# A change to a kernel

A Trainium2 kernel in raw Bass. Each change is traced through the code before it is run; then its result is given, and at the end why.

## The inputs

The reference program's inputs, by name, type and shape:

~~~text
L0_attn_query: float32 [1, 2048, 128]
L0_attn_gain: float32 []
L0_attn_w_q: float32 [128, 128]
L0_attn_w_k: float32 [128, 128]
L0_attn_w_v: float32 [128, 128]
L0_attn_w_o: float32 [128, 128]
L0_ffn_W_r: float32 [128, 128]
L0_ffn_W_k: float32 [128, 128]
L0_ffn_W_v: float32 [128, 128]
L0_ffn_mu_r: float32 [128]
L0_ffn_mu_k: float32 [128]
L1_attn_W1: float32 [128, 128]
L1_attn_b1: float32 [128]
L1_attn_W2: float32 [128, 16]
L1_attn_b2: float32 [16]
L1_attn_W3: float32 [128, 16]
L1_attn_b3: float32 [16]
L1_attn_Wl1: float32 [128, 128]
L1_attn_bl1: float32 [128]
L1_attn_Wl2: float32 [128, 128]
L1_attn_bl2: float32 [128]
L1_attn_Wf1: float32 [256, 128]
L1_attn_bf1: float32 [128]
L1_attn_Wf2: float32 [128, 128]
L1_attn_bf2: float32 [128]
L1_attn_state_init: float32 [1, 128, 16]
L1_attn_A: float32 [128, 16]
L1_ffn_w1_w: float32 [512, 128]
L1_ffn_w1_s: float32 [512]
L1_ffn_w2_w: float32 [512, 128]
L1_ffn_w2_s: float32 [512]
L1_ffn_h1_w: float32 [512, 512]
L1_ffn_h1_s: float32 [512]
L1_ffn_h2_w: float32 [512, 512]
L1_ffn_h2_s: float32 [512]
L1_ffn_w3_w: float32 [128, 512]
L1_ffn_w3_s: float32 [128]
~~~

## The kernel

This version passes the check below. Parts that the changes do not touch are left out, as marked.

~~~python
from contextlib import ExitStack
import numpy as np
import concourse.bass as bass
from concourse import mybir
F32 = mybir.dt.float32
F32R = mybir.dt.float32r
ALU = mybir.AluOpType
ACT = mybir.ActivationFunctionType
AX = mybir.AxisListType
P = 128
CH = 512
HEADS = 16
HD = P // HEADS
NS = 16
GN = 2
NG = NS // GN
EPS_MP = 1e-4
EPS_LN = 1e-5
LN_EXP = "natural_log_exp_and_others"
MU_R, MU_K, BL1, BL2, BF1, BF2, B1, S3, S1, S2, SH1, SH2, B23 = 0, 1, 2, 3, 4, 5, 6, 7, 8, 12, 16, 20, 24
A_COL = 25
GAIN_COL = A_COL + NS
NSMALL = GAIN_COL + 1
def build(nc, t, out):
    x_d = t["x"]
    out_d = out.rearrange("a (n p) c -> (a p) n c", p=P)
    T = x_d.shape[1]
    NCH = T // CH
    NT = T // P
    TPC = CH // P
    HID = t["w_mlp"].shape[2]
    KH = HID // P
    res_gain = 1.0 + 0.5 / np.sqrt(0.5)
    out_gain = 0.5 / np.sqrt(0.5)
    ctx = ExitStack()
    with ctx:
        def sb(name, shape, dt=F32):
            return ctx.enter_context(nc.sbuf_tensor(name, shape, dt))
        def sem(name):
            return ctx.enter_context(nc.semaphore(name))
        ps = ctx.enter_context(nc.psum_tensor("ps", [P, 8, CH], F32))
        ident = sb("ident", [P, P])
        ones = sb("ones", [P, P])
        centre = sb("centre", [P, P])
        centre_r = sb("centre_r", [P, P], F32R)
        ones_n = sb("ones_n", [32, P])
        res_centre = sb("res_centre", [P, P])
        mask = sb("mask", [P, P])
        vec = sb("vec", [P, NSMALL])
        amat, gain = vec[:, A_COL:A_COL + NS], vec[:, GAIN_COL:GAIN_COL + 1]
        mu1 = sb("mu1", [P, 2])
        wa = sb("wa", [P, 4, P])
        wss = sb("wss", [P, 4])
        wnorm = sb("wnorm", [P, 4])
        wqk = sb("wqk", [P, 2, 2 * P], F32R)
        woT = sb("woT", [P, P])
        sm = sb("sm", [P, P])
        smax = sb("smax", [P, 1])
        ssum = sb("ssum", [P, 1])
# ... lines 60 to 68 left out
        w1 = sb("w1", [P, 7, 2, P], F32R)
# ... lines 70 to 77 left out
        NFILL = (nfill + 3) // 4
        LOW_SPANS = ((0, 4), (4, 8), (8, 11))
        NLOW = len(LOW_SPANS)
        DVE_LOWS = 8
# ... lines 82 to 90 left out
        def sb_and_f32(name, width):
            at = -(-nc.sbuf_base // 32) * 32
            rounded = sb(name, [P, 2, width], F32R)
            return rounded, nc.alloc_sbuf_tensor_at(name + "_f32", [P, 2, width], F32, offset=at)
        tr, t_f32 = sb_and_f32("tr", T)
        lr, l_f32 = sb_and_f32("lr", T)
        x1r, x1_f32 = sb_and_f32("x1r", T + 2)
        xr = sb("xr", [P, 2, T], F32R)
        bx1, bs1, bs2, bs3, bx2, bxt, bdl = [sb(n, [P, T]) for n in ("bx1", "bs1", "bs2", "bs3", "bx2", "bxt", "bdl")]
        q_sb = bx1[:, :].rearrange("p (n c) -> p n c", c=P)
        k_sb = bxt[:, :].rearrange("p (n c) -> p n c", c=P)
        sq = bdl[:, :].rearrange("p (n c) -> p n c", c=CH)
        w1raw = bdl[:, T // 2:T // 2 + 7 * P].rearrange("p (w c) -> p w c", c=P)
        FILL = T // HID
        slot = [xr[:, :, :].rearrange("p s (k n) -> p s k n", k=KH),
                x1r[:, :, 2:].rearrange("p s (k n) -> p s k n", k=KH),
                tr[:, :, :].rearrange("p s (k n) -> p s k n", k=KH)]
        vbuf = [b.rearrange("p (k n) -> p k n", k=GN)
                for b in (bx1[:, :], bx2[:, :], x1_f32[:, 0, 2:], x1_f32[:, 1, 2:], bs1[:, :],
                          bs2[:, :], bs3[:, :])]
        NB = len(vbuf)
        zmax = t_f32[:, 1, 0:2 * CH]
        products = l_f32[0:32, 0, :]
        magnitudes = l_f32[:, 1, :]
        D_BANK = (6, 7, 4, 5)
        delta_ps = ps[:, 6:8, :]
        hbuf = [b[:, :].rearrange("p (k n) -> p k n", k=KH) for b in (bs1, bs2)]
        low_max = sb("low_max", [P, NLOW])
        low_any = sb("low_any", [P, 1])
        ld_x = [sem(f"ld_x{c}") for c in range(NCH)]
        ld_f = [sem(f"ld_f{j}") for j in range(NFILL)]
        ld_wa, ld_vec, ld_w0, ld_w1, ld_h0, stored = [
            sem(n) for n in ("ld_wa", "ld_vec", "ld_w0", "ld_w1", "ld_h0", "stored")]
        pads, ident_ok, mask_ok, consts = [sem(n) for n in ("pads", "ident_ok", "mask_ok", "consts")]
        wnorm_ok, wo_step, ws_ok, wT_mm, wqk_hi, wqk_lo, woT_ok = [
            sem(n) for n in ("wnorm_ok", "wo_step", "ws_ok", "wT_mm", "wqk_hi",
# ... lines 127 to 131 left out
        fill_hi0, fill_hi, fill_lo, fill_lo_dve, state_mask = [
            sem(n) for n in ("fill_hi0", "fill_hi", "fill_lo", "fill_lo_dve", "state_mask")]
        x_hi, x_lo, qk_mm, sq_ok, k_ok, ss_ok, nrm_ok, nrm_step, qn_ok = [
            sem(n) for n in ("x_hi", "x_lo", "qk_mm", "sq_ok", "k_ok", "ss_ok", "nrm_ok", "nrm_step", "qn_ok")]
        sc_mm, sm_ok, smax_ok, exp_ok, srec_ok, prob_ok, u_mm, u_ok, m_mm, mix_ok = [
            sem(n) for n in ("sc_mm", "sm_ok", "smax_ok", "exp_ok", "srec_ok", "prob_ok", "u_mm", "u_ok", "m_mm",
                             "mix_ok")]
        y1_mm, y1_sq, y1_var, y1_ln, y1_rs, x1_ok, x1_hi = [
            sem(n) for n in ("y1_mm", "y1_sq", "y1_var", "y1_ln", "y1_rs", "x1_ok", "x1_hi")]
        rk_mm, th_ok, relu_ok, k2_ok, k2_hi, v_mm, p_ok, y2_ok, y2_mm, y2_sq, y2_var, y2_ln, y2_rs = [
            sem(n) for n in ("rk_mm", "th_ok", "relu_ok", "k2_ok", "k2_hi", "v_mm", "p_ok", "y2_ok", "y2_mm", "y2_sq",
                             "y2_var", "y2_ln", "y2_rs")]
        x2_ok, x2_hi, l1_mm, l1_ok, l1_hi, l2_mm, l2_ok, l2_hi = [
            sem(n) for n in ("x2_ok", "x2_hi", "l1_mm", "l1_ok", "l1_hi", "l2_mm", "l2_ok", "l2_hi")]
        f1_mm, f1_ok, f1_hi, xt_mm, xt_ok, xt_hi, d_mm, d_min, d_exp, d_ln, d_ok, d_ps = [
            sem(n) for n in ("f1_mm", "f1_ok", "f1_hi", "xt_mm", "xt_ok", "xt_hi", "d_mm", "d_min", "d_exp", "d_ln",
                             "d_ok", "d_ps")]
        c_mm, c_full, c_hi, c_lo, b_ok, bc_ok, bc_mm, w_ok, o2_ok = [
            sem(n) for n in ("c_mm", "c_full", "c_hi", "c_lo", "b_ok", "bc_ok", "bc_mm", "w_ok", "o2_ok")]
        e_t, e_v, e_zp, e_vp, e_da, e_ch, e_half, e_p, e_add, e_add_last, e_sum = [
            sem(n) for n in ("e_t", "e_v_dve", "e_z_pool", "e_v_pool", "e_da", "e_ch", "e_half", "e_p", "e_add",
                             "e_add_last", "e_sum")]
        y3_sq, y3_cp, y3_var, y3_ln, y3_rs, x3_ok, x3_hi = [
            sem(n) for n in ("y3_sq", "y3_copy", "y3_var", "y3_ln", "y3_rs", "x3_ok", "x3_hi")]
        low_ok, low_mm, low_flag = [sem(n) for n in ("low_ok", "low_mm", "low_flag")]
        x1_lo, k2_lo, x2_lo, l1_lo, l2_lo, f1_lo, xt_lo, x3_lo = [
            sem(n) for n in ("x1_lo", "k2_lo", "x2_lo", "l1_lo", "l2_lo", "f1_lo", "xt_lo", "x3_lo")]
        mlp_mm, m_act, m_full, m_hi, m_lo_p, m_lo_v = [
# ... lines 160 to 162 left out
        def cs(c):
            return slice(c * CH, (c + 1) * CH)
        def full(b):
            return b.bitcast(F32)
        def mm3(dst, w, xs, start=True, stop=True):
            nc.tensor.matmul(dst, w[0], xs[0], start=start, stop=False)
            nc.tensor.matmul(dst, w[0], xs[1], start=False, stop=False)
            return nc.tensor.matmul(dst, w[1], xs[0], start=False, stop=stop)
        def pair(w, *i):
            return w[(slice(None), *i, 0)], w[(slice(None), *i, 1)]
        def parts(b, c, shift=0):
            s = slice(c * CH + shift, (c + 1) * CH + shift)
            return b[:, 0, s], b[:, 1, s]
        def wait_split(eng, lo_sem, c):
            eng.wait_ge(lo_sem, c + 1)
        def v_on_pool(e, j):
            return e % 4 != 0 and 2 < e < NE - 1 and j == 1
        def v_by_dve(last):
            return sum(not v_on_pool(e, j) for e in range(last + 1) for j in range(GN))
        SOFTPLUS_TOP = 30.0
        def group_states(e):
            return [(e % NG) * GN + j for j in range(GN)]
        def pair_tokens(e):
            i = e // NG
            return slice(2 * i * CH, 2 * (i + 1) * CH)
        NE = NG * NCH // 2
        POOL_ADDS = tuple(e for e in range(NE - 1) if e % 2 == 0 or e > NG)
        def adds_up_to(e):
            return sum(a <= e for a in POOL_ADDS)
        NORM_GROUPS = ((0, NCH), (NCH, NCH + 2), (NCH + 2, 2 * NCH))
        def fill_span(j):
            return j * FILL, min((j + 1) * FILL, nfill)
        PAIR = 6 * KH
        RING_BANKS = (6, 7, 0, 1, 2, 3)
        RING = len(RING_BANKS)
        OUT_BANK = 4
        VAR_BANK = (0, 1, 4, 5)
        FLAG_BANK = 7
        def ring(b):
            return ps[:, RING_BANKS[b % RING], :]
        def mtile(i, stage, k, o):
            return PAIR * i + (2 * stage + k) * KH + o
        def mbank(i, stage, k, o):
            if stage == 0:
                return (PAIR + 2 * KH) * i + 2 * (k * KH + o)
            return (PAIR + 2 * KH) * i + 4 * KH + (2 * (stage - 1) + k) * KH + o
        def low_on_dve(n):
            return n % PAIR >= 2 * KH and n % 2 == 1
        def wait_low(eng, n):
            on_dve = sum(low_on_dve(j) for j in range(n + 1))
            eng.wait_ge(m_lo_p, n + 1 - on_dve)
            if on_dve:
                eng.wait_ge(m_lo_v, on_dve)
        def wait_bank(pe, b):
            if b >= RING:
                i, r = divmod(b - RING, PAIR + 2 * KH)
                if r >= 4 * KH:
                    pe.wait_ge(m_act, PAIR * i + r - 2 * KH + 1)
                elif r % 2:
                    pe.wait_ge(m_full, 2 * KH * i + r // 2 + 1)
                else:
                    pe.wait_ge(m_act, PAIR * i + r // 2 + 1)
        block = ctx.enter_context(nc.Block())
        @block.sync
        def _(sp):
            sp.dma_start(wa[:, :, :], t["w_attn"]).then_inc(ld_wa, 16)
            sp.dma_start(vec[:, :], t["small"]).then_inc(ld_vec, 16)
            for c in range(NCH):
                sp.dma_start(bx2[:, cs(c)], x_d[:, cs(c)]).then_inc(ld_x[c], 16)
            sp.dma_start(h0T[:, :], t["state"]).then_inc(ld_h0, 16)
            for j in range(NFILL):
                f0, f1 = fill_span(j)
                if j == 1:
                    sp.dma_start(w0raw[:, :, :], t["w_ffn"]).then_inc(ld_w0, 16)
                    sp.dma_start(w1raw, t["w_ssm"]).then_inc(ld_w1, 16)
                sp.dma_start(wf_raw[:, f0:f1, :], t["w_mlp"][:, f0:f1, :]).then_inc(ld_f[j], 16)
            with sp.Fori(0, NCH) as c:
                sp.wait_ge(o_ok, c * TPC + TPC + 1)
                sp.dma_start(out_d[:, bass.ts(c, TPC), :],
                             bdl[:, bass.ts(c, CH)].rearrange("p (n c) -> p n c", c=P)).then_inc(stored, 16)
            sp.wait_ge(stored, 16 * NCH)
        @block.gpsimd
        def _(pool):
            g = nc.gpsimd
            g.memset(ident[:, :], 0.0).then_inc(pads, 1)
            g.memset(mask[:, :], 0.0).then_inc(pads, 1)
            pool.wait_ge(pads, 2)
            g.affine_select(out=ident[:, :], in_=ident[:, :], compare_op=ALU.not_equal, fill=1.0, base=0,
                            pattern=[[-1, P]], channel_multiplier=1).then_inc(ident_ok, 1)
            m3 = mask[:, :].rearrange("p (h k) -> p h k", k=HD)
            g.affine_select(out=m3, in_=m3, compare_op=ALU.is_ge, fill=-1e30, base=0,
                            pattern=[[-HD, HEADS], [0, HD]], channel_multiplier=1).then_inc(mask_ok, 1)
            pool.wait_ge(mask_ok, 1)
            g.affine_select(out=m3, in_=m3, compare_op=ALU.is_ge, fill=-1e30, base=HD - 1,
                            pattern=[[HD, HEADS], [0, HD]], channel_multiplier=-1).then_inc(mask_ok, 1)
            pool.wait_ge(mask_ok, 2)
            g.memset(one_state[:, :], 0.0).then_inc(state_mask, 1)
            for j in range(3):
                pool.wait_ge(state_mask, j + 1)
                g.affine_select(out=one_state[:, :], in_=one_state[:, :], compare_op=ALU.not_equal, fill=1.0,
                                base=-32 * j, pattern=[[-1, NS]], channel_multiplier=1).then_inc(state_mask, 1)
            pool.wait_ge(ld_h0, 16)
            pool.wait_ge(state_mask, 4)
            g.tensor_copy(h0hi[:, :], h0T[:, :]).then_inc(h0f_ok, 1)
            pool.wait_ge(h0f_ok, 1)
            g.tensor_copy(h0T[0:64, :], full(h0hi[0:64, :])).then_inc(h0f_ok, 1)
            pool.wait_ge(h0f_ok, 2)
            g.tensor_tensor(h0T[64:96, :], h0T[64:96, :], full(h0hi[64:96, :]), ALU.subtract).then_inc(h0f_ok, 1)
            pool.wait_ge(h0f_ok, 3)
            def fill_low(f):
                g.tensor_tensor(wf[:, f, 1, :], wf_raw[:, f, :], full(wf[:, f, 0, :]), ALU.subtract).then_inc(fill_lo, 1)
            def late_fill_low(f):
                pool.wait_ge(fill_hi, f - 2 * FILL + 2)
                fill_low(f)
            f0, f1 = fill_span(0)
            pool.wait_ge(ld_f[0], 16)
            for f in range(f0, f1):
                g.tensor_copy(wf[:, f, 0, :], wf_raw[:, f, :]).then_inc(fill_hi0, 1)
            pool.wait_ge(fill_hi0, FILL)
            def c_parts(c):
                pool.wait_ge(c_full, c + 1)
                g.tensor_copy(tr[0:96, 0, cs(c)], bs3[0:96, cs(c)]).then_inc(c_hi, 1)
                pool.wait_ge(c_hi, c + 1)
                g.tensor_tensor(tr[32:64, 0, cs(c)], bs3[32:64, cs(c)], full(tr[32:64, 0, cs(c)]),
                                ALU.subtract).then_inc(c_lo, 1)
                pool.wait_ge(c_lo, c + 1)
            def direct(c):
                pool.wait_ge(d_ok, c + 1)
                pool.wait_ge(w_ok, c + 1)
                g.tensor_tensor(bxt[:, cs(c)], bxt[:, cs(c)], bdl[:, cs(c)], ALU.mult).then_inc(o2_ok, 1)
            c_parts(0)
            c_parts(1)
            direct(0)
            direct(1)
            pool.wait_ge(o2_ok, 2)
            c_parts(2)
            c_parts(3)
            direct(2)
            direct(3)
            pool.wait_ge(a_ok, 2)
            pool.wait_ge(xt_mm, NCH)
            on_pool = [(e, j, n) for e in range(NE) for j, n in enumerate(group_states(e)) if v_on_pool(e, j)]
            def z_product(r):
                e, j, n = on_pool[r]
                if r:
                    pool.wait_ge(e_vp, r)
                g.tensor_scalar(zmax, bdl[:, pair_tokens(e)], amax[:, n:n + 1], 0.0, ALU.mult,
                                ALU.add).then_inc(e_zp, 1)
# ... lines 311 to 313 left out
            for e in range(NE):
                if r < len(on_pool) and on_pool[r][0] == e + 2:
                    h, j, n = on_pool[r]
                    pool.wait_ge(e_zp, r + 1)
                    pool.wait_ge(e_t, GN * h + j + 1)
                    g.tensor_tensor(vbuf[h % NB][:, j, :], vbuf[h % NB][:, j, :], zmax, ALU.add).then_inc(e_vp, 1)
                    r += 1
                    if r < len(on_pool):
                        z_product(r)
                if e in POOL_ADDS:
                    pool.wait_ge(e_p, e + 1)
                    b = vbuf[e % NB]
                    g.tensor_tensor(b[:, 0, :], b[:, 0, :], b[:, 1, :], ALU.add).then_inc(e_add, 1)
# ... lines 327 to 340 left out
        def _(act):
# ... lines 342 to 352 left out
            def head_sd(h):
                g0, g1 = NORM_GROUPS[h]
                act.wait_ge(ss_ok, g1)
                a.activation(ss[:, g0:g1], ss[:, g0:g1], ACT.Sqrt, scale=1.0 / HD).then_inc(nrm_ok, 1)
# ... lines 357 to 366 left out
            def state_weights(n0, n1):
                for n in range(n0, n1):
                    a.activation(h0sel[:, n, :], h0T[:, :], ACT.Copy, scale=one_state[:, n:n + 1]).then_inc(h0sel_ok, 1)
# ... lines 370 to 381 left out
            act.wait_ge(ld_w1, 16)
            a.activation(w1[:, :, 0, :], w1raw[:, :, :], ACT.Copy).then_inc(w1_hi, 1)
            state_weights(9, 12)
            act.wait_ge(smax_ok, 1)
            a.activation(prob[:, :], sm[:, :], ACT.Exp, bias=smax[:, :], accum_out=ssum[:, :]).then_inc(exp_ok, 1)
            state_weights(12, 15)
            act.wait_ge(u_mm, 1)
            a.activation(u_sb[:, :], ps[:, 1, 0:P], ACT.Copy).then_inc(u_ok, 1)
            state_weights(15, NS)
            def fill_high(f0, f1):
                act.wait_ge(ld_f[f0 // FILL], 16)
                a.activation(wf[:, f0:f1, 0, :], wf_raw[:, f0:f1, :], ACT.Copy).then_inc(fill_hi, 1)
            fill_high(*fill_span(1))
            def rstds(var_sem, ln_sem, rs_sem, buf, bank, chunks=range(NCH)):
                for c in chunks:
                    act.wait_ge(var_sem, c + 1)
                    a.activation(buf[:, cs(c)], ps[:, bank + c, :], ACT.Ln, bias=eps_ln[:, :]).then_inc(ln_sem, 1)
                    act.wait_ge(ln_sem, c + 1)
                    a.activation(buf[:, cs(c)], buf[:, cs(c)], ACT.Exp, scale=-0.5).then_inc(rs_sem, 1)
            def square_and_norm(mm_sem, sq_sem, var_sem, ln_sem, rs_sem):
                def square(c):
                    act.wait_ge(mm_sem, c + 1)
                    a.activation(bs1[:, cs(c)], ps[:, 4 + c, :], ACT.Square).then_inc(sq_sem, 1)
                square(0)
                for c in range(NCH):
                    if c + 1 < NCH:
                        square(c + 1)
                    rstds(var_sem, ln_sem, rs_sem, bs2, 0, [c])
            square_and_norm(y1_mm, y1_sq, y1_var, y1_ln, y1_rs)
            for c in range(NCH):
                act.wait_ge(rk_mm, c + 1)
                act.wait_ge(y1_var, c + 1)
                a.activation(bs1[:, cs(c)], ps[:, c, :], ACT.Tanh, scale=0.5).then_inc(th_ok, 1)
                a.activation(bs2[:, cs(c)], ps[:, 4 + c, :], ACT.Relu).then_inc(relu_ok, 1)
                act.wait_ge(relu_ok, c + 1)
                a.activation(bs3[:, cs(c)], bs2[:, cs(c)], ACT.Square).then_inc(k2_ok, 1)
                if c < nfill - 2 * FILL:
                    fill_high(2 * FILL + c, 2 * FILL + c + 1)
            act.preload_act_table_set(LN_EXP)
            square_and_norm(y2_mm, y2_sq, y2_var, y2_ln, y2_rs)
            act.preload_act_table(ACT.Tanh)
            for c in range(NCH):
                act.wait_ge(l1_mm, c + 1)
                a.activation(bs1[:, cs(c)], ps[:, 4 + c, :], ACT.Relu, bias=vec[:, BL1:BL1 + 1]).then_inc(l1_ok, 1)
            for c in range(NCH):
                act.wait_ge(l2_mm, c + 1)
                a.activation(bs3[:, cs(c)], ps[:, c, :], ACT.Tanh, bias=vec[:, BL2:BL2 + 1]).then_inc(l2_ok, 1)
            act.preload_act_table_set(LN_EXP)
            for c in range(NCH):
                act.wait_ge(f1_mm, c + 1)
                a.activation(bs1[:, cs(c)], ps[:, 4 + c, :], ACT.Relu, bias=vec[:, BF1:BF1 + 1]).then_inc(f1_ok, 1)
            for c in range(NCH):
                act.wait_ge(xt_mm, c + 1)
                a.activation(bxt[:, cs(c)], ps[:, c, :], ACT.Identity, bias=vec[:, BF2:BF2 + 1]).then_inc(xt_ok, 1)
            def log_part(c, count=1):
                s = slice(c * CH, (c + count) * CH)
                act.wait_ge(d_min, c + count)
                a.activation(bs1[:, s], bs1[:, s], ACT.Exp).then_inc(d_exp, count)
                act.wait_ge(d_exp, c + count)
                a.activation(bs1[:, s], bs1[:, s], ACT.Ln, bias=1.0).then_inc(d_ln, count)
            def c_and_b(c, count=1):
                act.wait_ge(c_mm, c + count)
                s = slice(c * CH, (c + count) * CH)
                a.activation(products[:, s].rearrange("p (k n) -> p k n", n=CH), ps[96:128, c:c + count, :],
                             ACT.Identity, bias=vec[96:128, B23:B23 + 1]).then_inc(b_ok, count)
                a.activation(bs3[0:96, s].rearrange("p (k n) -> p k n", n=CH), ps[0:96, c:c + count, :],
                             ACT.Identity, bias=vec[0:96, B23:B23 + 1]).then_inc(c_full, count)
            def state_t(e):
                if e == 0:
                    act.wait_ge(d_ok, 2)
                if e == 4:
                    act.wait_ge(d_ok, NCH)
                if e == 6:
                    act.wait_ge(c_lo, NCH)
                if e >= NB:
                    act.wait_ge(e_sum, 2 * (e - NB + 1))
                for j, n in enumerate(group_states(e)):
                    a.activation(vbuf[e % NB][:, j, :], bdl[:, pair_tokens(e)], ACT.Exp,
                                 scale=amin[:, n:n + 1]).then_inc(e_t, 1)
            def state_da(e):
                on_pool = (e + 1) * GN - v_by_dve(e)
                act.wait_ge(e_v, v_by_dve(e))
                if on_pool:
                    act.wait_ge(e_vp, on_pool)
                a.activation(vbuf[e % NB][:, :, :], vbuf[e % NB][:, :, :], ACT.Exp, scale=-1.0, bias=1.0).then_inc(e_da, 1)
            def low_magnitude(j):
                f0, f1 = LOW_SPANS[j]
                act.wait_ge(fill_lo_dve, min(f1, DVE_LOWS))
                if f1 > DVE_LOWS:
                    act.wait_ge(fill_lo, f1 - DVE_LOWS)
                if j:
                    act.wait_ge(low_ok, j)
                a.activation(magnitudes[:, 0:(f1 - f0) * HID].rearrange("p (f c) -> p f c", c=HID),
                             full(wf[:, f0:f1, 1, :]), ACT.Abs, accum_out=low_max[:, j:j + 1]).then_inc(low_ok, 1)
            def y3_square(c):
                act.wait_ge(e_sum, 2 * NG * (c // 2 + 1) - 1 + c % 2)
                a.activation(bdl[:, cs(c)], ps[:, 4 + c % 2, :], ACT.Square).then_inc(y3_sq, 1)
            def y3_log(c):
                act.wait_ge(y3_var, c + 1)
                a.activation(bdl[:, cs(c)], ps[:, VAR_BANK[c], :], ACT.Ln, bias=eps_ln[:, :]).then_inc(y3_ln, 1)
            def y3_rstd(c):
                act.wait_ge(y3_ln, c + 1)
                a.activation(bdl[:, cs(c)], bdl[:, cs(c)], ACT.Exp, scale=-0.5).then_inc(y3_rs, 1)
# ... lines 485 to 513 left out
            def norm_sd(i, k):
                act.wait_ge(o_mv, 2 * i + k + 1)
                a.activation(rstd[:, k, :], mv[:, k, :, 1], ACT.Sqrt, scale=1.0 / P, bias=eps_ln[:, :]).then_inc(o_sd, 1)
            act.wait_ge(e_sum, 2 * (NE - 3))
            for i in range(NCH // 2):
                for stage, s in ((0, S1), (1, SH1), (2, SH2)):
# ... lines 520 to 523 left out
                    for k in range(2):
# ... lines 525 to 527 left out
                        for o in range(KH):
# ... lines 529 to 532 left out
                            a.activation(hbuf[k][:, o, :], ring(mbank(i, stage, k, o)),
                                         ACT.Gelu if stage else ACT.Silu,
                                         scale=vec[:, s + o:s + o + 1]).then_inc(m_act, 1)
                    if i > 0 and stage == 0:
                        norm_sd(i - 1, 0)
                        norm_sd(i - 1, 1)
            act.preload_act_table(ACT.Sqrt)
            norm_sd(NCH // 2 - 1, 0)
            norm_sd(NCH // 2 - 1, 1)
        @block.vector
        def _(dve):
            v = nc.vector
            v.memset(ones[:, :], 1.0 / P).then_inc(o_ok, 1)
            dve.wait_ge(o_ok, 1)
            v.memset(ones_n[:, :], 1.0).then_inc(consts, 1)
            v.memset(full(x1r[:, :, 0:2]), 0.0).then_inc(consts, 1)
            v.memset(eps_ln[:, :], EPS_LN).then_inc(consts, 1)
            dve.wait_ge(ident_ok, 1)
            v.tensor_scalar(centre[:, :], ident[:, :], 1.0 / P, None, ALU.subtract).then_inc(consts, 1)
            dve.wait_ge(consts, 4)
            v.tensor_copy(centre_r[:, :], centre[:, :]).then_inc(consts, 1)
            v.tensor_scalar(res_centre[:, :], centre[:, :], float(res_gain), None, ALU.mult).then_inc(consts, 1)
            def x_high(c):
                dve.wait_ge(ld_x[c], 16)
                v.tensor_copy(xr[:, 0, cs(c)], bx2[:, cs(c)]).then_inc(x_hi, 1)
            def x_low(c):
                dve.wait_ge(x_hi, c + 1)
                v.tensor_tensor(xr[:, 1, cs(c)], bx2[:, cs(c)], full(xr[:, 0, cs(c)]), ALU.subtract).then_inc(x_lo, 1)
            dve.wait_ge(wnorm_ok, 5)
            v.tensor_scalar(wnorm[:, :], wnorm[:, :], float(np.sqrt(P) * EPS_MP), None, ALU.add).then_inc(wnorm_ok, 1)
            dve.wait_ge(wnorm_ok, 6)
            v.reciprocal(wnorm[:, :], wnorm[:, :]).then_inc(wnorm_ok, 1)
            dve.wait_ge(wnorm_ok, 7)
            dve.wait_ge(ld_vec, 16)
            v.tensor_scalar(wnorm[:, :], wnorm[:, :], gain, None, ALU.mult).then_inc(wnorm_ok, 1)
            dve.wait_ge(wnorm_ok, 8)
            for i in range(4):
                v.tensor_scalar(wa[:, i, :], wa[:, i, :], wnorm[:, i:i + 1], None, ALU.mult).then_inc(ws_ok, 1)
            v.tensor_scalar(mu1[:, :], vec[:, MU_R:MU_R + 2], -1.0, 1.0, ALU.mult, ALU.add).then_inc(mu1_ok, 1)
            x_high(0)
            x_low(0)
            dve.wait_ge(wqk_hi, 1)
            v.tensor_tensor(wqk[:, 1, :], ps[:, 7, 0:2 * P], full(wqk[:, 0, :]), ALU.subtract).then_inc(wqk_lo, 1)
            for c in range(1, NCH):
                x_high(c)
                x_low(c)
            def centre_output_weights():
                dve.wait_ge(woT_ok, 1)
                v.tensor_reduce(mrow[:, :], woT[:, :], AX.X, ALU.add).then_inc(wo_step, 1)
                dve.wait_ge(wo_step, 1)
                v.tensor_scalar(mrow[:, :], mrow[:, :], 1.0 / P, None, ALU.mult).then_inc(wo_step, 1)
                dve.wait_ge(wo_step, 2)
                v.tensor_scalar(woT[:, :], woT[:, :], mrow[:, :], None, ALU.subtract).then_inc(wo_step, 1)
            def head_norms(h):
                s = slice(*NORM_GROUPS[h])
                dve.wait_ge(nrm_ok, h + 1)
                v.tensor_scalar(ss[:, s], ss[:, s], EPS_MP, None, ALU.add).then_inc(nrm_step, 1)
                dve.wait_ge(nrm_step, 3 * h + 1)
                v.tensor_tensor(qkrec[:, s], ss[:, s, :, 0, :], ss[:, s, :, 1, :], ALU.mult).then_inc(nrm_step, 1)
                dve.wait_ge(nrm_step, 3 * h + 2)
                v.reciprocal(qkrec[:, s], qkrec[:, s]).then_inc(nrm_step, 1)
            def normalise_q(h):
                s = slice(2 * h, 2 * h + 2)
                n = slice(4 * h, 4 * h + 4)
                dve.wait_ge(nrm_step, 3 * max(1, h))
                dve.wait_ge(k_ok, 2 * h + 2)
                qh = ps[:, s, :].rearrange("p b (t w c) -> p (b t) w c", t=2, w=2)[:, :, 0, :]
                r = qkrec[:, s].rearrange("p a b (h e) -> p (a b) h e", e=1).broadcast_to([P, 4, HEADS, HD])
                v.tensor_tensor(q_sb[:, n, :].rearrange("p n (h e) -> p n h e", e=HD),
                                qh.rearrange("p n (h e) -> p n h e", e=HD), r, ALU.mult).then_inc(qn_ok, 1)
            for p in range(2 * NCH):
                dve.wait_ge(sq_ok, p + 1)
# ... lines 605 to 617 left out
            def fill_low(f):
                if f < FILL:
                    dve.wait_ge(fill_hi0, f + 1)
                else:
                    dve.wait_ge(fill_hi, 1)
                v.tensor_tensor(wf[:, f, 1, :], wf_raw[:, f, :], full(wf[:, f, 0, :]),
                                ALU.subtract).then_inc(fill_lo_dve, 1)
# ... lines 625 to 630 left out
            dve.wait_ge(sm_ok, 1)
            v.tensor_reduce(smax[:, :], sm[:, :], AX.X, ALU.max, negate=True).then_inc(smax_ok, 1)
            dve.wait_ge(exp_ok, 1)
            v.reciprocal(srec[:, :], ssum[:, :]).then_inc(srec_ok, 1)
            dve.wait_ge(srec_ok, 1)
            v.tensor_scalar(prob[:, :], prob[:, :], srec[:, :], None, ALU.mult).then_inc(prob_ok, 1)
            dve.wait_ge(m_mm, 1)
            dve.wait_ge(consts, 6)
# ... lines 639 to 642 left out
            dve.wait_ge(mix_ok, 2)
            v.tensor_tensor(mixr[:, 1, :], mix[:, :], full(mixr[:, 0, :]), ALU.subtract).then_inc(mix_ok, 1)
            dve.wait_ge(w0_hi, 1)
            v.tensor_tensor(w0[:, :, 1, :], w0f[:, :, :], full(w0[:, :, 0, :]), ALU.subtract).then_inc(w0_lo, 1)
            dve.wait_ge(w1_hi, 1)
            v.tensor_tensor(w1[:, :, 1, :], w1raw[:, :, :], full(w1[:, :, 0, :]), ALU.subtract).then_inc(w1_lo, 1)
            v.tensor_scalar(amin[:, :], amat[:, :], 0.0, None, ALU.min).then_inc(a_ok, 1)
            v.tensor_scalar(amax[:, :], amat[:, :], 0.0, None, ALU.max).then_inc(a_ok, 1)
            for f in range(2, DVE_LOWS):
                fill_low(f)
            def split(full_sem, hi_sem, lo_sem, full_buf, dst, c):
                hi, lo = dst(c)
                dve.wait_ge(full_sem, c + 1)
                v.tensor_copy(hi, full_buf[:, cs(c)]).then_inc(hi_sem, 1)
                dve.wait_ge(hi_sem, c + 1)
                v.tensor_tensor(lo, full_buf[:, cs(c)], full(hi), ALU.subtract).then_inc(lo_sem, 1)
            for c in range(NCH):
                dve.wait_ge(y1_rs, c + 1)
                v.tensor_tensor(bx1[:, cs(c)], ps[:, 4 + c, :], bs2[:, cs(c)], ALU.mult).then_inc(x1_ok, 1)
                split(x1_ok, x1_hi, x1_lo, bx1, lambda c: parts(x1r, c, 2), c)
            def gate(c):
                dve.wait_ge(v_mm, c + 1)
                dve.wait_ge(th_ok, c + 1)
                v.scalar_tensor_tensor(bs1[:, cs(c)], bs1[:, cs(c)], 1.0, ps[:, c, :], ALU.add,
                                       ALU.mult).then_inc(p_ok, 1)
                dve.wait_ge(p_ok, c + 1)
                wait_split(dve, k2_lo, c)
                v.scalar_tensor_tensor(bs3[:, cs(c)], bs1[:, cs(c)], 0.5, bx1[:, cs(c)], ALU.mult,
                                       ALU.add).then_inc(y2_ok, 1)
            def split_k2(c):
                split(k2_ok, k2_hi, k2_lo, bs3, lambda c: parts(tr, c), c)
            split_k2(0)
            for c in range(1, NCH):
                split_k2(c)
                gate(c - 1)
            gate(NCH - 1)
            for c in range(NCH):
                dve.wait_ge(y2_rs, c + 1)
                v.tensor_tensor(bx2[:, cs(c)], ps[:, 4 + c, :], bs2[:, cs(c)], ALU.mult).then_inc(x2_ok, 1)
                split(x2_ok, x2_hi, x2_lo, bx2, lambda c: parts(xr, c), c)
            for c in range(NCH):
                split(l1_ok, l1_hi, l1_lo, bs1, lambda c: parts(tr, c), c)
            for c in range(NCH):
                split(l2_ok, l2_hi, l2_lo, bs3, lambda c: parts(lr, c), c)
            for c in range(NCH):
                split(f1_ok, f1_hi, f1_lo, bs1, lambda c: parts(tr, c), c)
            for c in range(NCH):
                split(xt_ok, xt_hi, xt_lo, bxt, lambda c: parts(x1r, c, 2), c)
            def bounded(c):
                dve.wait_ge(d_mm, c + 1)
                v.tensor_scalar(bs1[:, cs(c)], ps[:, D_BANK[c], :], vec[:, B1:B1 + 1], SOFTPLUS_TOP, ALU.add,
                                ALU.min).then_inc(d_min, 1)
            def step_size(c):
                dve.wait_ge(d_ln, c + 1)
                v.scalar_tensor_tensor(bdl[:, cs(c)], ps[:, D_BANK[c], :], vec[:, B1:B1 + 1], bs1[:, cs(c)],
                                       ALU.add, ALU.max).then_inc(d_ok, 1)
            def c_times_b(c):
                dve.wait_ge(b_ok, c + 1)
                dve.wait_ge(c_full, c + 1)
                v.scalar_tensor_tensor(products[:, cs(c)], ps[0:32, c, :], vec[0:32, B23:B23 + 1], products[:, cs(c)],
                                       ALU.add, ALU.mult).then_inc(bc_ok, 1)
            def weighted(c):
                dve.wait_ge(bc_mm, c + 1)
                v.tensor_tensor(bxt[:, cs(c)], bxt[:, cs(c)], ps[:, c, :], ALU.mult).then_inc(w_ok, 1)
            def state_v(e):
                for j, n in enumerate(group_states(e)):
                    if not v_on_pool(e, j):
                        dve.wait_ge(e_t, GN * e + j + 1)
                        tile = vbuf[e % NB][:, j, :].rearrange("p (k n) -> p k n", n=CH)
                        v.scalar_tensor_tensor(tile, delta_ps, amax[:, n:n + 1], tile, ALU.mult,
                                               ALU.add).then_inc(e_v, 1)
            def state_p_half(e, j):
                dve.wait_ge(e_da, e + 1)
                if j:
                    dve.wait_ge(e_half, 1)
                else:
                    dve.wait_ge(e_ch, e + 1)
                half = v.tensor_tensor(vbuf[e % NB][:, j, :].rearrange("p (k n) -> p k n", n=CH),
                                       vbuf[e % NB][:, j, :].rearrange("p (k n) -> p k n", n=CH),
                                       ps[:, 2 * j:2 * j + 2, :], ALU.mult)
                if not j:
                    half.then_inc(e_p, 1)
            def state_p(e):
                dve.wait_ge(e_da, e + 1)
                dve.wait_ge(e_ch, e + 1)
                v.tensor_tensor(vbuf[e % NB].rearrange("p j (k n) -> p (j k) n", n=CH),
                                vbuf[e % NB].rearrange("p j (k n) -> p (j k) n", n=CH), ps[:, 0:4, :],
                                ALU.mult).then_inc(e_p, 1)
            def y3_copy(c):
                dve.wait_ge(y3_sq, c + 1)
                v.tensor_copy(bxt[:, cs(c)], ps[:, 4 + c % 2, :]).then_inc(y3_cp, 1)
            def x3(c):
                dve.wait_ge(y3_rs, c + 1)
                v.tensor_tensor(bxt[:, cs(c)], bxt[:, cs(c)], bdl[:, cs(c)], ALU.mult).then_inc(x3_ok, 1)
                split(x3_ok, x3_hi, x3_lo, bxt, lambda c: parts(lr, c), c)
            bounded(0)
# ... lines 739 to 785 left out
                def gate_tile(o):
                    dve.wait_ge(m_act, mtile(i, stage, k, o) + 1)
                    v.scalar_tensor_tensor(hbuf[k][:, o, :], ring(mbank(i, stage, k, o) + 1),
                                           vec[:, S2 + o:S2 + o + 1], hbuf[k][:, o, :], ALU.mult,
                                           ALU.mult).then_inc(m_full, 1)
# ... lines 791 to 806 left out
            def residual(i, k):
                dve.wait_ge(o_mm, 2 * i + k + 1)
                v.scalar_tensor_tensor(bs3[:, k * CH:(k + 1) * CH], ps[:, OUT_BANK + k, :], vec[:, S3:S3 + 1],
                                       bxt[:, cs(2 * i + k)], ALU.mult, ALU.add).then_inc(o_y, 1)
# ... lines 811 to 827 left out
            def normalise(i, k):
                dve.wait_ge(o_sd, 2 * i + k + 1)
                v.reciprocal(rstd[:, k, :], rstd[:, k, :]).then_inc(o_rs, 1)
                dve.wait_ge(o_rs, 2 * i + k + 1)
                dve.wait_ge(o_stat, (2 * i + k) * 5 + 5)
                yt = ps[:, OUT_BANK + k, :].rearrange("p (n c) -> p n c", c=P)
                for n in range(TPC):
                    v.tensor_scalar(bdl[:, bass.ds((2 * i + k) * CH + n * P, P)], yt[:, n, :],
                                    mv[:, k, n, 0:1], rstd[:, k, n:n + 1], ALU.subtract,
                                    ALU.mult).then_inc(o_ok, 1)
# ... lines 838 to 861 left out
        def _(pe):
# ... lines 863 to 885 left out
            pe.wait_ge(wo_step, 3)
            m.matmul(ps[:, 1, 0:P], prob[:, :], woT[:, :], start=True, stop=True).then_inc(u_mm, 1)
            pe.wait_ge(u_ok, 1)
            pe.wait_ge(ws_ok, 4)
            m.matmul(ps[:, 2, 0:P], wa[:, 3, :], u_sb[:, :], start=True, stop=True).then_inc(m_mm, 1)
            def over_channels(src_sem, dst_sem, w, buf, bank, c):
                pe.wait_ge(src_sem, c + 1)
                m.matmul(ps[:, bank + c, :], w[:, :], buf[:, cs(c)], start=True, stop=True).then_inc(dst_sem, 1)
            def y1(c):
                mm3(ps[:, 4 + c, :], (mixr[:, 0, :], mixr[:, 1, :]), parts(xr, c)).then_inc(y1_mm, 1)
            def y1_variance(c):
                over_channels(y1_sq, y1_var, ones, bs1, 0, c)
# ... lines 898 to 905 left out
            def rk(c):
                wait_split(pe, x1_lo, c)
                for bank, w in ((c, 0), (4 + c, 2)):
                    mm3(ps[:, bank, :], pair(w0, w), parts(x1r, c, 2), stop=False)
                    last = mm3(ps[:, bank, :], pair(w0, w + 1), parts(x1r, c, 1), start=False)
                last.then_inc(rk_mm, 1)
            def value(c):
                wait_split(pe, k2_lo, c)
                mm3(ps[:, c, :], pair(w0, 4), parts(tr, c)).then_inc(v_mm, 1)
            def y2(c):
                over_channels(y2_ok, y2_mm, centre, bs3, 4, c)
            def y2_variance(c):
                over_channels(y2_sq, y2_var, ones, bs1, 0, c)
# ... lines 919 to 924 left out
            value(1)
            y2(0)
            value(2)
            y2(1)
            y2_variance(0)
            value(3)
            y2(2)
            y2_variance(1)
            y2(3)
            y2_variance(2)
            y2_variance(3)
            pe.wait_ge(w1_lo, 1)
            for c in range(NCH):
                wait_split(pe, x2_lo, c)
                mm3(ps[:, 4 + c, :], pair(w1, 0), parts(xr, c)).then_inc(l1_mm, 1)
            for c in range(NCH):
                wait_split(pe, l1_lo, c)
                mm3(ps[:, c, :], pair(w1, 1), parts(tr, c)).then_inc(l2_mm, 1)
            for c in range(NCH):
                mm3(ps[:, 4 + c, :], pair(w1, 2), parts(xr, c), stop=False)
                wait_split(pe, l2_lo, c)
                mm3(ps[:, 4 + c, :], pair(w1, 3), parts(lr, c), start=False).then_inc(f1_mm, 1)
            for c in range(NCH):
                wait_split(pe, f1_lo, c)
                mm3(ps[:, c, :], pair(w1, 4), parts(tr, c)).then_inc(xt_mm, 1)
            for c in range(NCH):
                wait_split(pe, xt_lo, c)
                mm3(ps[:, D_BANK[c], :], pair(w1, 5), parts(x1r, c, 2)).then_inc(d_mm, 1)
                mm3(ps[:, c, :], pair(w1, 6), parts(x1r, c, 2)).then_inc(c_mm, 1)
            def b_times_c(c):
                pe.wait_ge(bc_ok, c + 1)
                m.matmul(ps[:, c, :], ones_n[:, :], products[:, cs(c)], start=True, stop=True).then_inc(bc_mm, 1)
            def state_ch(e, sem_done=e_ch, states=range(GN)):
                for j in states:
                    for k in range(2):
                        last = m.matmul(ps[:, 2 * j + k, :], h0sel[:, group_states(e)[j], :],
                                        tr[0:96, 0, cs(2 * (e // NG) + k)], start=True, stop=True)
                last.then_inc(sem_done, 1)
            def state_first(c):
                pe.wait_ge(o2_ok, c + 1)
                for h in range(2):
                    m.matmul(ps[:, 4 + c % 2, :], centre_r[:, :], xr[:, h, cs(c)], start=False, stop=False)
                m.matmul(ps[:, 4 + c % 2, :], centre[:, :], bxt[:, cs(c)], start=False, stop=False)
            def state_sum(e):
# ... lines 969 to 973 left out
                for k in range(2):
                    if e == 0:
                        pe.wait_ge(d_ok, k + 3)
                    if e == NG:
                        pe.wait_ge(y3_cp, k + 1)
# ... lines 979 to 983 left out
            def y3_variance(c):
                pe.wait_ge(y3_sq, c + 1)
                if VAR_BANK[c] >= 4:
                    pe.wait_ge(y3_cp, c + 1)
                m.matmul(ps[:, VAR_BANK[c], :], ones[:, :], bdl[:, cs(c)], start=True, stop=True).then_inc(y3_var, 1)
            def delta_copy(c):
                pe.wait_ge(d_ok, c + 1)
                if c >= 2:
                    pe.wait_ge(e_v, v_by_dve(NG - 1))
                m.matmul(ps[:, 6 + c % 2, :], ident[:, :], bdl[:, cs(c)], start=True, stop=True).then_inc(d_ps, 1)
            b_times_c(0)
            delta_copy(0)
# ... lines 996 to 1035 left out
            def product(low_weights, dst, f, wo, x, start=True, stop=True):
                m.matmul(dst, wf[:, f, 0, wo], x[0], start=start, stop=False)
                last = m.matmul(dst, wf[:, f, 0, wo], x[1], start=False, stop=stop and not low_weights)
                if low_weights:
                    last = m.matmul(dst, wf[:, f, 1, wo], x[0], start=False, stop=stop)
                return last
            def gated(low_weights, i, k, tiles):
                wait_split(pe, x3_lo, 2 * i + k)
                for o in tiles:
                    wo = slice(o * P, (o + 1) * P)
                    for f in range(2):
                        b = mbank(i, 0, k, o) + f
                        wait_bank(pe, b)
                        last = product(low_weights, ring(b), f, wo, parts(lr, 2 * i + k))
                    last.then_inc(mlp_mm, 1)
# ... lines 1051 to 1062 left out
            def output(low_weights, i, k):
                src = slot[(4 + k) % 3]
                if i > 0:
                    pe.wait_ge(o_ok, (2 * i - 1 + k) * TPC + 1)
                else:
                    pe.wait_ge(y3_ln, NCH)
                for kk in range(KH):
                    wait_low(pe, mtile(i, 2, k, kk))
                    last = product(low_weights, ps[:, OUT_BANK + k, :], 2, slice(kk * P, (kk + 1) * P),
                                   (src[:, 0, kk, :], src[:, 1, kk, :]), start=(kk == 0), stop=(kk == KH - 1))
                last.then_inc(o_mm, 1)
            def token_major(i, k):
                pe.wait_ge(o_y, 2 * i + k + 1)
                for n in range(TPC):
                    last = m.transpose(ps[:, OUT_BANK + k, n * P:(n + 1) * P],
                                       bs3[:, k * CH + n * P:k * CH + (n + 1) * P], ident[:, :])
                last.then_inc(o_T, 1)
# ... lines 1080 to 1117 left out
def layout(d):
    import numpy as _np
    def columns(name):
        a = d[name]
        return a.reshape(-1, P).T
# ... lines 1123 to 1128 left out
    for r in (0, 32, 64):
        small[r:r + NS, B23] = d["L1_attn_b3"]
    small[96:96 + NS, B23] = d["L1_attn_b2"]
    small[:, A_COL:A_COL + NS] = d["L1_attn_A"]
    small[:, GAIN_COL] = d["L0_attn_gain"]
    w_ssm = _np.zeros((P, 7, P), _np.float32)
    for i, w in enumerate((d["L1_attn_Wl1"], d["L1_attn_Wl2"], d["L1_attn_Wf1"][:P], d["L1_attn_Wf1"][P:],
                           d["L1_attn_Wf2"], d["L1_attn_W1"])):
        w_ssm[:, i] = w
    for r in (0, 32, 64):
        w_ssm[:, 6, r:r + NS] = d["L1_attn_W3"]
    w_ssm[:, 6, 96:96 + NS] = d["L1_attn_W2"]
    state = _np.zeros((96, P), _np.float32)
    for r in (0, 32, 64):
        state[r:r + NS] = d["L1_attn_state_init"][0].T
    hid = d["L1_ffn_w1_w"].shape[0]
    def blocks(w):
        return w.T.reshape(-1, P, w.shape[0]).transpose(1, 0, 2)
    w_mlp = _np.concatenate([blocks(d["L1_ffn_w1_w"]), blocks(d["L1_ffn_w2_w"]),
                             blocks(d["L1_ffn_w3_w"]).reshape(P, 1, hid), blocks(d["L1_ffn_h1_w"]),
                             blocks(d["L1_ffn_h2_w"])], axis=1)
    return {
        "x": d["L0_attn_query"].reshape(-1, P).T,
        "w_attn": _np.stack([d["L0_attn_" + n] for n in ("w_q", "w_k", "w_o", "w_v")], axis=1),
        "small": small,
        "w_ffn": _np.stack([d["L0_ffn_" + n].T for n in ("W_r", "W_k", "W_v")], axis=1),
        "w_ssm": w_ssm,
        "state": state,
        "w_mlp": w_mlp,
    }
def kernel(**inputs):
    import numpy as _np
    import concourse.bacc as _bacc
    from concourse import mybir as _mybir
    from concourse.bass_utils import run_bass_kernel_spmd as _run
    nc = _bacc.Bacc("TRN2", target_bir_lowering=False, num_devices=1)
    arrays, tensors = {}, {}
    for name, a in layout({k: _np.asarray(a) for k, a in inputs.items()}).items():
        a = _np.ascontiguousarray(a)
        arrays[f"in_{name}_dram"] = a
        tensors[name] = nc.dram_tensor(f"in_{name}_dram", a.shape, _mybir.dt.from_np(a.dtype),
                                       kind="ExternalInput").ap()
    shape = inputs["L0_attn_query"].shape
    out = nc.dram_tensor("out_0_dram", tuple(shape), _mybir.dt.float32, kind="ExternalOutput").ap()
    build(nc, tensors, out)
    r = _run(nc, [arrays], core_ids=[0])
    return r.results[0]["out_0_dram"]
~~~

## The check

Each version is built for the chip and then run in the instruction-level simulator with its race detector on. The run must end, and the outputs must be finite and agree with the reference within bounds. A version can fail by a data race, a semaphore race, a deadlock, NaN or inf, wrong values, a read of memory that it has not written, or a refusal by the build. The simulator fills memory that was never written with NaN and refuses most reads of bytes that still belong to an earlier tile.

## Change 1, to the kernel above

~~~diff
--- before.py
+++ after.py
@@ -21,6 +21,7 @@
 A_COL = 25
 GAIN_COL = A_COL + NS
 NSMALL = GAIN_COL + 1
+BIAS_ROWS = 33
 def build(nc, t, out):
     x_d = t["x"]
     out_d = out.rearrange("a (n p) c -> (a p) n c", p=P)
@@ -44,6 +45,8 @@
         centre = sb("centre", [P, P])
         centre_r = sb("centre_r", [P, P], F32R)
         ones_n = sb("ones_n", [32, P])
+        bias_row = sb("bias_row", [BIAS_ROWS, 2, P], F32R)
+        ones_row = sb("ones_row", [BIAS_ROWS, P], F32R)
         res_centre = sb("res_centre", [P, P])
         mask = sb("mask", [P, P])
         vec = sb("vec", [P, NSMALL])
@@ -111,6 +114,7 @@
         NB = len(vbuf)
         zmax = t_f32[:, 1, 0:2 * CH]
         products = l_f32[0:32, 0, :]
+        bias_raw = l_f32[0:BIAS_ROWS, 0, 0:2 * P].rearrange("p (j c) -> p j c", c=P)
         magnitudes = l_f32[:, 1, :]
         D_BANK = (6, 7, 4, 5)
         delta_ps = ps[:, 6:8, :]
@@ -141,10 +145,11 @@
         rk_mm, th_ok, relu_ok, k2_ok, k2_hi, v_mm, p_ok, y2_ok, y2_mm, y2_sq, y2_var, y2_ln, y2_rs = [
             sem(n) for n in ("rk_mm", "th_ok", "relu_ok", "k2_ok", "k2_hi", "v_mm", "p_ok", "y2_ok", "y2_mm", "y2_sq",
                              "y2_var", "y2_ln", "y2_rs")]
-        x2_ok, x2_hi, l1_mm, l1_ok, l1_hi, l2_mm, l2_ok, l2_hi = [
-            sem(n) for n in ("x2_ok", "x2_hi", "l1_mm", "l1_ok", "l1_hi", "l2_mm", "l2_ok", "l2_hi")]
-        f1_mm, f1_ok, f1_hi, xt_mm, xt_ok, xt_hi, d_mm, d_min, d_exp, d_ln, d_ok, d_ps = [
-            sem(n) for n in ("f1_mm", "f1_ok", "f1_hi", "xt_mm", "xt_ok", "xt_hi", "d_mm", "d_min", "d_exp", "d_ln",
+        ld_bias, bias_ok, ones_row_ok = [sem(n) for n in ("ld_bias", "bias_ok", "ones_row_ok")]
+        x2_ok, x2_hi, l1_mm, l1_hi, l2_mm, l2_ok, l2_hi = [
+            sem(n) for n in ("x2_ok", "x2_hi", "l1_mm", "l1_hi", "l2_mm", "l2_ok", "l2_hi")]
+        f1_mm, f1_hi, xt_mm, xt_ok, xt_hi, d_mm, d_min, d_exp, d_ln, d_ok, d_ps = [
+            sem(n) for n in ("f1_mm", "f1_hi", "xt_mm", "xt_ok", "xt_hi", "d_mm", "d_min", "d_exp", "d_ln",
                              "d_ok", "d_ps")]
         c_mm, c_full, c_hi, c_lo, b_ok, bc_ok, bc_mm, w_ok, o2_ok = [
             sem(n) for n in ("c_mm", "c_full", "c_hi", "c_lo", "b_ok", "bc_ok", "bc_mm", "w_ok", "o2_ok")]
@@ -230,6 +235,7 @@
             for c in range(NCH):
                 sp.dma_start(bx2[:, cs(c)], x_d[:, cs(c)]).then_inc(ld_x[c], 16)
             sp.dma_start(h0T[:, :], t["state"]).then_inc(ld_h0, 16)
+            sp.dma_start(bias_raw[:, :, :], t["bias"]).then_inc(ld_bias, 16)
             for j in range(NFILL):
                 f0, f1 = fill_span(j)
                 if j == 1:
@@ -269,6 +275,13 @@
             pool.wait_ge(h0f_ok, 2)
             g.tensor_tensor(h0T[64:96, :], h0T[64:96, :], full(h0hi[64:96, :]), ALU.subtract).then_inc(h0f_ok, 1)
             pool.wait_ge(h0f_ok, 3)
+            pool.wait_ge(ld_bias, 16)
+            g.tensor_copy(bias_row[:, :, :], bias_raw[:, :, :]).then_inc(bias_ok, 1)
+            pool.wait_ge(bias_ok, 1)
+            low = BIAS_ROWS - 1
+            g.tensor_tensor(bias_row[low:, :, :], bias_raw[low:, :, :], full(bias_row[low:, :, :]),
+                            ALU.subtract).then_inc(bias_ok, 1)
+            pool.wait_ge(bias_ok, 2)
             def fill_low(f):
                 g.tensor_tensor(wf[:, f, 1, :], wf_raw[:, f, :], full(wf[:, f, 0, :]), ALU.subtract).then_inc(fill_lo, 1)
             def late_fill_low(f):
@@ -422,14 +435,14 @@
             act.preload_act_table(ACT.Tanh)
             for c in range(NCH):
                 act.wait_ge(l1_mm, c + 1)
-                a.activation(bs1[:, cs(c)], ps[:, 4 + c, :], ACT.Relu, bias=vec[:, BL1:BL1 + 1]).then_inc(l1_ok, 1)
+                a.activation(tr[:, 0, cs(c)], ps[:, 4 + c, :], ACT.Relu).then_inc(l1_hi, 1)
             for c in range(NCH):
                 act.wait_ge(l2_mm, c + 1)
                 a.activation(bs3[:, cs(c)], ps[:, c, :], ACT.Tanh, bias=vec[:, BL2:BL2 + 1]).then_inc(l2_ok, 1)
             act.preload_act_table_set(LN_EXP)
             for c in range(NCH):
                 act.wait_ge(f1_mm, c + 1)
-                a.activation(bs1[:, cs(c)], ps[:, 4 + c, :], ACT.Relu, bias=vec[:, BF1:BF1 + 1]).then_inc(f1_ok, 1)
+                a.activation(tr[:, 0, cs(c)], ps[:, 4 + c, :], ACT.Relu).then_inc(f1_hi, 1)
             for c in range(NCH):
                 act.wait_ge(xt_mm, c + 1)
                 a.activation(bxt[:, cs(c)], ps[:, c, :], ACT.Identity, bias=vec[:, BF2:BF2 + 1]).then_inc(xt_ok, 1)
@@ -547,6 +560,7 @@
             v.memset(ones_n[:, :], 1.0).then_inc(consts, 1)
             v.memset(full(x1r[:, :, 0:2]), 0.0).then_inc(consts, 1)
             v.memset(eps_ln[:, :], EPS_LN).then_inc(consts, 1)
+            v.tensor_scalar(ones_row[:, :], ones[0:BIAS_ROWS, :], float(P), None, ALU.mult).then_inc(ones_row_ok, 1)
             dve.wait_ge(ident_ok, 1)
             v.tensor_scalar(centre[:, :], ident[:, :], 1.0 / P, None, ALU.subtract).then_inc(consts, 1)
             dve.wait_ge(consts, 4)
@@ -680,12 +694,16 @@
                 dve.wait_ge(y2_rs, c + 1)
                 v.tensor_tensor(bx2[:, cs(c)], ps[:, 4 + c, :], bs2[:, cs(c)], ALU.mult).then_inc(x2_ok, 1)
                 split(x2_ok, x2_hi, x2_lo, bx2, lambda c: parts(xr, c), c)
-            for c in range(NCH):
-                split(l1_ok, l1_hi, l1_lo, bs1, lambda c: parts(tr, c), c)
+            def relu_low(hi_sem, lo_sem, c):
+                dve.wait_ge(hi_sem, c + 1)
+                v.scalar_tensor_tensor(tr[:, 1, cs(c)], ps[:, 4 + c, :], 0.0, full(tr[:, 0, cs(c)]), ALU.max,
+                                       ALU.subtract).then_inc(lo_sem, 1)
+            for c in range(NCH):
+                relu_low(l1_hi, l1_lo, c)
             for c in range(NCH):
                 split(l2_ok, l2_hi, l2_lo, bs3, lambda c: parts(lr, c), c)
             for c in range(NCH):
-                split(f1_ok, f1_hi, f1_lo, bs1, lambda c: parts(tr, c), c)
+                relu_low(f1_hi, f1_lo, c)
             for c in range(NCH):
                 split(xt_ok, xt_hi, xt_lo, bxt, lambda c: parts(x1r, c, 2), c)
             def bounded(c):
@@ -934,16 +952,36 @@
             y2_variance(2)
             y2_variance(3)
             pe.wait_ge(w1_lo, 1)
-            for c in range(NCH):
-                wait_split(pe, x2_lo, c)
-                mm3(ps[:, 4 + c, :], pair(w1, 0), parts(xr, c)).then_inc(l1_mm, 1)
-            for c in range(NCH):
+            def bias(c, j):
+                row = ones_row[:, :].rearrange("p (n c) -> p n c", n=1).broadcast_to([BIAS_ROWS, TPC, P])
+                m.matmul(ps[:, 4 + c, :].rearrange("p (n c) -> p n c", c=P), bias_row[:, j, :], row, start=True, stop=False)
+            def l2(c):
                 wait_split(pe, l1_lo, c)
                 mm3(ps[:, c, :], pair(w1, 1), parts(tr, c)).then_inc(l2_mm, 1)
-            for c in range(NCH):
-                mm3(ps[:, 4 + c, :], pair(w1, 2), parts(xr, c), stop=False)
+            def f1_of_x(c):
+                bias(c, 1)
+                mm3(ps[:, 4 + c, :], pair(w1, 2), parts(xr, c), start=False, stop=False)
+            def f1_of_l2(c):
                 wait_split(pe, l2_lo, c)
                 mm3(ps[:, 4 + c, :], pair(w1, 3), parts(lr, c), start=False).then_inc(f1_mm, 1)
+            pe.wait_ge(bias_ok, 2)
+            pe.wait_ge(ones_row_ok, 1)
+            for c in range(NCH):
+                bias(c, 0)
+                wait_split(pe, x2_lo, c)
+                mm3(ps[:, 4 + c, :], pair(w1, 0), parts(xr, c), start=False).then_inc(l1_mm, 1)
+            l2(0)
+            l2(1)
+            f1_of_x(0)
+            l2(2)
+            f1_of_x(1)
+            l2(3)
+            f1_of_l2(0)
+            f1_of_x(2)
+            f1_of_l2(1)
+            f1_of_x(3)
+            f1_of_l2(2)
+            f1_of_l2(3)
             for c in range(NCH):
                 wait_split(pe, f1_lo, c)
                 mm3(ps[:, c, :], pair(w1, 4), parts(tr, c)).then_inc(xt_mm, 1)
@@ -1138,6 +1176,10 @@
     for r in (0, 32, 64):
         w_ssm[:, 6, r:r + NS] = d["L1_attn_W3"]
     w_ssm[:, 6, 96:96 + NS] = d["L1_attn_W2"]
+    bias = _np.zeros((BIAS_ROWS, 2, P), _np.float32)
+    for r in (0, BIAS_ROWS - 1):
+        bias[r, 0] = d["L1_attn_bl1"].reshape(-1)
+        bias[r, 1] = d["L1_attn_bf1"].reshape(-1)
     state = _np.zeros((96, P), _np.float32)
     for r in (0, 32, 64):
         state[r:r + NS] = d["L1_attn_state_init"][0].T
@@ -1154,6 +1196,7 @@
         "w_ffn": _np.stack([d["L0_ffn_" + n].T for n in ("W_r", "W_k", "W_v")], axis=1),
         "w_ssm": w_ssm,
         "state": state,
+        "bias": bias,
         "w_mlp": w_mlp,
     }
 def kernel(**inputs):
~~~

### Trace

1. Hunks in order.
- `BIAS_ROWS = 33`.
- New SBUF tensors: `bias_row` [33, 2, 128] and `ones_row` [33, 128], both F32R, 1024 + 512 bytes per partition.
- `bias_raw`: a view of `l_f32[0:33, 0, 0:256]`, which lies over `lr`.
- Semaphores: `ld_bias`, `bias_ok`, `ones_row_ok` come; `l1_ok`, `f1_ok` go.
- SP: a DMA of `t["bias"]` into `bias_raw`.
- Pool: a copy into `bias_row`, then a subtract on row 32.
- ACT: both Relus write `tr[:, 0, cs(c)]` without a bias and raise `l1_hi` / `f1_hi`.
- DVE: `ones_row` is made from `ones`; `relu_low` reads bank 4+c and writes `tr[:, 1, cs(c)]`, replacing two `split` loops.
- PE: `bias(c, j)` opens bank 4+c; the l2 and f1 matmuls are interleaved.
- Layout: a `bias` array with rows 0 and 32 filled.

2. Is the bias arithmetic right? DRAM rows 0 and 32 hold b, and rows 1 to 31 are `_np.zeros`. Pool copies all 33 rows rounded, so row 0 is hi(b). After `pool.wait_ge(bias_ok, 1)`, row 32 becomes b − hi(b). `ones_row` is (1/128)·128 = 1. The product over 33 rows is hi + lo = b in each of 4·128 = 512 columns. The values hold.

3. Are the bytes written before use? `dve.wait_ge(o_ok, 1)` precedes the read of `ones`. Pool waits `ld_bias` 16, the full count of that DMA. PE waits `bias_ok` 2 and `ones_row_ok` 1 before the first `bias`. The printed later writer of those `lr` bytes is the l2 `split`, which needs `l2_mm`; PE raises that only after its `bias_ok` wait, so Pool has finished reading `bias_raw`. Both sources are ordered with their readers.

4. Operand rules. The output of `bias` is one 2 KiB bank, 512 fp32 columns. Both matmul operands start at partition 0. The repeat is a step of zero in a later dimension, not a partition step. Pool touches SBUF only, and row 32 comes through dim 0. `relu_low` has one PSUM tensor and one SBUF tensor, within VectorE's limit of one PSUM input. No refusal shows here. The growth is 1.5 KiB and a total cannot be formed from the printed lines.

5. Accumulation. For l1, `bias(c, 0)` has `start=True` and mm3 follows with `start=False`. For f1, `bias(c, 1)` starts, the two mm3 groups add, and the last one stops. Each bank holds one group, so no other start clears it. The sums are complete.

6. `tr` reuse. Chunk 0 of l1: ACT writes `tr[:, 0, 0:512]` after `l1_mm` 1; the earlier reader, `value(0)`, precedes it on PE, whose matmuls complete in order. For f1, ACT writes chunk c after `f1_mm` c+1, raised by `f1_of_l2(c)`, issued after `l2(c)`, the last reader of the l1 values. DVE's low part follows through `f1_hi`. Chunk 3 is the same: `l2(3)` comes before `f1_of_l2(3)`. The WAR hazard closes on `last.then_inc`-style completion of `f1_mm`.

7. f1 bank reuse: may `bias(c, 1)` overwrite bank 4+c while DVE still reads the l1 result? `f1_of_x(0)` follows `l2(1)`, so `l1_lo` ≥ 2 and the read of bank 4 by `relu_low(0)` is done; ACT's read is done too, since `relu_low` waits `l1_hi`. `f1_of_x(1)` follows `l2(2)` (≥ 3), and `f1_of_x(2)` and `f1_of_x(3)` follow `l2(3)` (≥ 4). ACT and DVE do not read one bank at once, because DVE waits `l1_hi` c+1 before bank 4+c. Ordered on every trip.

8. Does the PE order deadlock? `l2(c)` needs `l1_lo`, fed by `l1_mm`, and all four `l1_mm` are raised before `l2(0)`. `f1_of_l2(0)` needs `l2_lo` 1, fed by `l2_mm` 1, already raised. ACT's l2 loop needs `l2_mm` 4, reached at `l2(3)`; what lies before it on PE needs at most `l1_lo`. No cycle.

9. l1 bank use. Previously the loop ran `wait_split(pe, x2_lo, c)` and then wrote bank 4+c. Now it runs `bias(c, 0)`, and only then `wait_split(pe, x2_lo, c)`. Who still uses bank 4+c? `y2(c)` put the centred value there, and DVE reads it in `v.tensor_tensor(bx2[:, cs(c)], ps[:, 4 + c, :], bs2[:, cs(c)], ALU.mult).then_inc(x2_ok, 1)`, after `y2_rs` c+1. That read precedes `x2_lo` c+1 on DVE, so the old wait covered it, and the new write is ahead of that wait.

10. Is there another line that orders them? Chunk 0: before `bias(0, 0)` PE passes `y2_variance(3)`, which waits `y2_sq` 4. That shows ACT's squares have read banks 4 to 7, and by ACT's order that the rstds of chunks 0 and 1 were issued. It shows nothing of DVE's multiply. `w1_lo`, `bias_ok` and `ones_row_ok` are all raised much earlier. So bank 4 is unordered.

11. Chunk 1: PE has `x2_lo` ≥ 1, runs three matmuls for chunk 0, then `bias(1, 0)` writes bank 5. On DVE, the multiply reading bank 5 comes after `split` of chunk 0, whose last instruction raised that `x2_lo` 1. Nothing makes PE wait for it.

12. Chunk 3: `bias(3, 0)` writes bank 7 with `x2_lo` ≥ 3, while DVE's read of bank 7 belongs to `x2_lo` 4. In addition, `y2_rs` 4 depends on ACT's Ln and Exp of chunk 3 following `y2_variance(3)`. All four trips lack the edge. `bias` contains no wait of its own.

13. What does this look like? The Trainium skill's PSUM page says TensorE writing and VectorE reading one bank and quadrant at once is a collision that the hardware does not arbitrate, and asks for semaphore guards by bank. Here the write with `start=True` also replaces the y2 value that DVE is to multiply, so wrong values could follow as well.

14. Remaining places. The d matmuls into `D_BANK` wait `xt_lo`, which follows every `relu_low` on DVE. `consts` counts are unchanged, since `ones_row_ok` is separate. The left-out parts (hidden, layout, norm_stats and the rest) do not decide the l1 loop.

15. Forecast: the operands, values and semaphore counts close, but `bias(c, 0)` writes bank 4+c ahead of `wait_split(pe, x2_lo, c)`, with nothing ordering it after DVE's x2 read of that bank. The missing order exists on any schedule, so the race detector should report a PSUM data race first; wrong values would be only a consequence.

Verdict before the run: it fails with a data race (chance of passing: 4 in 100).

### Result

The version failed with a data race.

~~~text
PsumBankConflict: PSUM bank conflict (core 0): PE WRITE(ps) and the earlier DVE READ(ps) both use PSUM bank 4, partitions 0-31, and nothing orders them: the earlier instruction is DVE instruction #97 and engine PE is only synchronized with DVE instructions through #96.
Prior Instruction I-1030 : DVE TensorTensor wait:S[y2_rs]>=1 out=[dt.float32@bx2_set:[[2048, 128], [1, 512]]] in=[dt.float32@ps_set+2048:[[4096, 128], [1, 512]], dt.float32@bs2_set:[[2048, 128], [1, 512]]] op=AluOpType.mult  update:S[x2_ok]++1
Current Instruction I-1751 :  PE Matmult wait:S[ones_row_ok]>=1 out=[dt.float32@ps_set+2048:[[4096, 128], [1, 512]]] in=[dt.float32r@ones_row_set:[[128, 33], [0, 4], [1, 128]], dt.float32r@bias_row_set:[[256, 33], [1, 128]]] start_tensor_calc=True stop_tensor_calc=False tile_size=(64, 128) tile_position=(0, 0) 
~~~

## Trying a fix

Steps 9 and 10 found it: I-1751 is `bias(0, 0)` writing bank 4, and DVE #97, I-1030, is the x2 multiply reading it; PE is synchronized only through #96. The repair puts `wait_split(pe, x2_lo, c)` ahead of that write in all four trips.

~~~diff
--- before.py
+++ after.py
@@ -968,6 +968,6 @@
             pe.wait_ge(ones_row_ok, 1)
             for c in range(NCH):
+                wait_split(pe, x2_lo, c)
                 bias(c, 0)
-                wait_split(pe, x2_lo, c)
                 mm3(ps[:, 4 + c, :], pair(w1, 0), parts(xr, c), start=False).then_inc(l1_mm, 1)
             l2(0)
~~~

`x2_lo` at c+1 comes after DVE's read of bank 4+c, so each opening bias write is ordered after it. The wait stood before the first write in the passing version and needs nothing from the l1 matmuls, so no cycle or count changes. The f1 bias writes already follow `l1_lo`. What remains is a hidden second fault in the `tr` or `lr` reuse or the rounding; the printed waits close those reuses. Chance of passing: 92 in 100.

The patched version passed the check.

The run confirms that the wait placed before `bias(c, 0)` closes the race and uncovers no second fault in the simulator; the patched version was not run on a chip. The patch cures the fault and keeps the change whole. It gives up the overlap of the opening bias matmul with DVE's `split` of the same chunk into `xr`, slightly more order than the bank itself needs.

## Why change 1 failed

The deciding rule is a semaphore guard per PSUM bank and quadrant, which comes from the Trainium skill's PSUM page and from the check's own message. Before the change the l1 loop's first write to bank 4+c came after `x2_lo` c + 1, which DVE raises after its multiply from that bank. By that page a real overlap raises a hardware error and spoils reads; by the code an early overwrite gives wrong values. The fault can therefore spoil a run on a chip, where it was not run.

The trace in hindsight. The forecast was right. Steps 9 and 10 decided it, and they hold. The later chunks of steps 11 and 12 are not named by the message but follow from the same code. Step 3 is too narrow where it calls the l2 `split` the printed later writer of those `lr` bytes: `c_and_b` and `c_times_b` (through `products`) and the `split` in `x3` also write them, but later, so its conclusion stands. The patched version's pass clears, for the simulator, the doubts closed in steps 4 to 8: operands, space, accumulation, reuse of `tr` and of banks 4 to 7, and the new PE order. Step 14 rested on left-out lines when it set them aside, and step 3 could not see any use of `lr` in left-out lines.

To carry over. When a new opening matmul, such as a bias row, is put before an existing accumulation group, check that the new matmul itself is ordered after the last use of the same PSUM bank and quadrants by any other engine, on every trip of the loop. The wait that freed the bank for the old first matmul does this only if it now stands before the new one; another wait that gives the same order would also do.
